# Bank layout, first-hop wave and flow-control counts of the seventeen-hop propagation phase

A Trainium2 kernel in raw Bass, reviewed for correctness before it was run.

## The reference

~~~python
import numpy as np
import jax
import jax.numpy as jnp
def _softmax(x, axis=-1):
    return jax.nn.softmax(x, axis=axis)
def _gelu(x):
    return jax.nn.gelu(x, approximate=True)
def _silu(x):
    return jax.nn.silu(x)
def _sigmoid(x):
    return jax.nn.sigmoid(x)
def _layernorm(x, axis=-1, eps=1e-05):
    m = jnp.mean(x, axis=axis, keepdims=True)
    v = jnp.var(x, axis=axis, keepdims=True)
    return (x - m) / jnp.sqrt(v + eps)
def _scatter_add(tgt, idx, src, axis=0):
    return tgt.at[idx].add(src)
def _segment_sum(src, seg, n):
    return jax.ops.segment_sum(src, seg, n)
kernel_name = 'mk_gnn_resnorm_d4_gnn_r16_1fafc5'
def setup_inputs(seed: int=0):
    np.random.seed(seed)
    _w = jnp.asarray
    def _rec_inputs():
        import jax
        import jax.numpy as jnp
        _gk = jax.random.key(seed)
        x = -0.0001006 + 1 * jax.random.normal(jax.random.fold_in(_gk, 1), (3125, 96), jnp.float32)
        _s = jax.random.randint(jax.random.fold_in(_gk, 2), (25000,), 0, 3125, jnp.int32)
        _d = jax.random.randint(jax.random.fold_in(_gk, 3), (25000,), 0, 3125, jnp.int32)
        _loop = jnp.arange(3125, dtype=jnp.int32)
        src = jnp.concatenate([_s, _d, _loop])
        dst = jnp.concatenate([_d, _s, _loop])
        _o = jnp.argsort(dst, stable=True)
        src = src[_o]
        dst = dst[_o]
        edge_attr_32 = 0.000196303 + 1.00016 * jax.random.normal(jax.random.fold_in(_gk, 11), (53125, 32), jnp.float32)
        return (x, src, dst, edge_attr_32)
    x, src, dst, edge_attr_32 = _rec_inputs()
    def _L0_gnn_setup():
        import jax, jax.numpy as jnp
        import numpy as np
        N_NODES = 3125
        N_FEAT = 96
        N_EDGES = 50000
        K_HOPS = 2
        key = jax.random.key(seed)
        k1, k2 = jax.random.split(key)
        x = jax.random.normal(k1, (N_NODES, N_FEAT), dtype=jnp.float32)
        edge_index = jax.random.randint(k2, (2, N_EDGES), 0, N_NODES, dtype=jnp.int64)
        return {'x': x, 'edge_index': edge_index}
    _L0_gnn_all = _L0_gnn_setup()
    _L0_gnn_in = {k: v for k, v in _L0_gnn_all.items() if k in ()}
    del _L0_gnn_all
    def _L1_gnn_setup():
        import jax, jax.numpy as jnp
        import numpy as np
        N, E = (3125, 50000)
        DIN = DOUT = 96
        DE = 32
        def _egnn_conv(x, src, dst, edge_attr, W_msg, W_edge, W_root, b):
            msg = x[src] @ W_msg + edge_attr @ W_edge
            agg = jax.ops.segment_max(msg, dst, num_segments=x.shape[0])
            agg = jnp.where(jnp.isneginf(agg), 0.0, agg)
            return agg + x @ W_root + b
        key = jax.random.key(seed)
        ks = jax.random.split(key, 10)
        rn = lambda k, sh, sc: jax.random.normal(k, sh, jnp.float32) * sc
        return {'X': rn(ks[0], (N, DIN), 1.0), 'edge_index': jax.random.randint(ks[1], (2, E), 0, N, jnp.int32), 'edge_attr': rn(ks[2], (E, DE), 1.0), 'W1_msg': rn(ks[3], (DIN, DOUT), DIN ** (-0.5)), 'W1_edge': rn(ks[4], (DE, DOUT), DE ** (-0.5)), 'W1_root': rn(ks[5], (DIN, DOUT), DIN ** (-0.5)), 'b1': jnp.zeros((DOUT,), jnp.float32), 'W2_msg': rn(ks[6], (DOUT, DOUT), DOUT ** (-0.5)), 'W2_edge': rn(ks[7], (DE, DOUT), DE ** (-0.5)), 'W2_root': rn(ks[8], (DOUT, DOUT), DOUT ** (-0.5)), 'b2': jnp.zeros((DOUT,), jnp.float32)}
    _L1_gnn_all = _L1_gnn_setup()
    _L1_gnn_in = {k: v for k, v in _L1_gnn_all.items() if k in ('W1_msg', 'W1_edge', 'W1_root', 'b1', 'W2_msg', 'W2_edge', 'W2_root', 'b2')}
    del _L1_gnn_all
    def _L2_gnn_setup():
        import jax, jax.numpy as jnp
        import numpy as np
        K = 16
        ALPHA = 0.1
        key = jax.random.key(seed)
        k1, k2 = jax.random.split(key)
        N, E, D = (3125, 50000, 96)
        x = jax.random.normal(k1, (N, D), dtype=jnp.float32)
        edge_index = jax.random.randint(k2, (2, E), 0, N, dtype=jnp.int64)
        return {'x': x, 'edge_index': edge_index}
    _L2_gnn_all = _L2_gnn_setup()
    _L2_gnn_in = {k: v for k, v in _L2_gnn_all.items() if k in ()}
    del _L2_gnn_all
    def _L3_gnn_setup():
        import jax, jax.numpy as jnp
        import numpy as np
        from jax.ops import segment_sum
        N_NODES = 3125
        N_EDGES = 50000
        D_IN = 96
        D_OUT = 96
        EPS = 1e-05
        def _gcn_conv(x, row, col, n, W, b):
            ones = jnp.ones(row.shape[0], dtype=x.dtype)
            deg = segment_sum(ones, col, num_segments=n)
            dinv = jnp.where(deg > 0, jax.lax.rsqrt(deg), 0.0)
            norm = dinv[row] * dinv[col]
            xw = x @ W
            msg = xw[row] * norm[:, None]
            return segment_sum(msg, col, num_segments=n) + b
        key = jax.random.key(seed)
        ks = jax.random.split(key, 9)
        return {'x': jax.random.normal(ks[0], (N_NODES, D_IN), dtype=jnp.float32), 'edge_index': jax.random.randint(ks[1], (2, N_EDGES), 0, N_NODES, dtype=jnp.int64), 'W1': jax.random.normal(ks[2], (D_IN, D_IN), dtype=jnp.float32) / np.sqrt(D_IN), 'b1': jax.random.normal(ks[3], (D_IN,), dtype=jnp.float32) * 0.1, 'gn_weight': 1.0 + 0.1 * jax.random.normal(ks[4], (D_IN,), dtype=jnp.float32), 'gn_bias': 0.1 * jax.random.normal(ks[5], (D_IN,), dtype=jnp.float32), 'gn_mean_scale': 1.0 + 0.1 * jax.random.normal(ks[6], (D_IN,), dtype=jnp.float32), 'W2': jax.random.normal(ks[7], (D_IN, D_OUT), dtype=jnp.float32) / np.sqrt(D_IN), 'b2': jax.random.normal(ks[8], (D_OUT,), dtype=jnp.float32) * 0.1}
    _L3_gnn_all = _L3_gnn_setup()
    _L3_gnn_in = {k: v for k, v in _L3_gnn_all.items() if k in ('W1', 'b1', 'gn_weight', 'gn_bias', 'gn_mean_scale', 'W2', 'b2')}
    del _L3_gnn_all
    return {'x': x, 'src': src, 'dst': dst, 'edge_attr_32': edge_attr_32, 'L1_gnn_W1_msg': _L1_gnn_in['W1_msg'], 'L1_gnn_W1_edge': _L1_gnn_in['W1_edge'], 'L1_gnn_W1_root': _L1_gnn_in['W1_root'], 'L1_gnn_b1': _L1_gnn_in['b1'], 'L1_gnn_W2_msg': _L1_gnn_in['W2_msg'], 'L1_gnn_W2_edge': _L1_gnn_in['W2_edge'], 'L1_gnn_W2_root': _L1_gnn_in['W2_root'], 'L1_gnn_b2': _L1_gnn_in['b2'], 'L3_gnn_W1': _L3_gnn_in['W1'], 'L3_gnn_b1': _L3_gnn_in['b1'], 'L3_gnn_gn_weight': _L3_gnn_in['gn_weight'], 'L3_gnn_gn_bias': _L3_gnn_in['gn_bias'], 'L3_gnn_gn_mean_scale': _L3_gnn_in['gn_mean_scale'], 'L3_gnn_W2': _L3_gnn_in['W2'], 'L3_gnn_b2': _L3_gnn_in['b2']}
def reference(x, src, dst, edge_attr_32, L1_gnn_W1_msg, L1_gnn_W1_edge, L1_gnn_W1_root, L1_gnn_b1, L1_gnn_W2_msg, L1_gnn_W2_edge, L1_gnn_W2_root, L1_gnn_b2, L3_gnn_W1, L3_gnn_b1, L3_gnn_gn_weight, L3_gnn_gn_bias, L3_gnn_gn_mean_scale, L3_gnn_W2, L3_gnn_b2):
    import jax
    import jax.numpy as jnp
    def _L0_gnn_ref(x, edge_index):
        import jax, jax.numpy as jnp
        import numpy as np
        N_NODES = 3125
        N_FEAT = 96
        N_EDGES = 50000
        K_HOPS = 2
        N = x.shape[0]
        loops = jnp.arange(N, dtype=edge_index.dtype)
        src = jnp.concatenate([edge_index[0], loops])
        dst = jnp.concatenate([edge_index[1], loops])
        ew = jnp.ones(src.shape[0], dtype=x.dtype)
        deg = jax.ops.segment_sum(ew, dst, num_segments=N)
        deg_inv_sqrt = jnp.where(deg > 0, jax.lax.rsqrt(deg), jnp.zeros_like(deg))
        norm = deg_inv_sqrt[src] * ew * deg_inv_sqrt[dst]
        def hop(h):
            return jax.ops.segment_sum(norm[:, None] * h[src], dst, num_segments=N)
        h = x
        for _ in range(K_HOPS):
            h = hop(h)
        return h
    def _L1_gnn_ref(X, edge_index, edge_attr, W1_msg, W1_edge, W1_root, b1, W2_msg, W2_edge, W2_root, b2):
        import jax, jax.numpy as jnp
        import numpy as np
        N, E = (3125, 50000)
        DIN = DOUT = 96
        DE = 32
        def _egnn_conv(x, src, dst, edge_attr, W_msg, W_edge, W_root, b):
            msg = x[src] @ W_msg + edge_attr @ W_edge
            agg = jax.ops.segment_max(msg, dst, num_segments=x.shape[0])
            agg = jnp.where(jnp.isneginf(agg), 0.0, agg)
            return agg + x @ W_root + b
        src, dst = (edge_index[0], edge_index[1])
        c1 = jax.nn.leaky_relu(_egnn_conv(X, src, dst, edge_attr, W1_msg, W1_edge, W1_root, b1))
        c2 = jax.nn.leaky_relu(_egnn_conv(c1, src, dst, edge_attr, W2_msg, W2_edge, W2_root, b2))
        return c2
    def _L2_gnn_ref(x, edge_index):
        import jax, jax.numpy as jnp
        import numpy as np
        K = 16
        ALPHA = 0.1
        N = x.shape[0]
        loop = jnp.arange(N, dtype=edge_index.dtype)
        row = jnp.concatenate([edge_index[0], loop])
        col = jnp.concatenate([edge_index[1], loop])
        deg = jax.ops.segment_sum(jnp.ones_like(col, dtype=x.dtype), col, num_segments=N)
        deg_inv_sqrt = jnp.where(deg > 0, jax.lax.rsqrt(jnp.maximum(deg, 1e-30)), 0.0)
        norm = (deg_inv_sqrt[row] * deg_inv_sqrt[col])[:, None]
        h = x
        for _ in range(K):
            h_neighbors = jax.ops.segment_sum(norm * h[row], col, num_segments=N)
            h = (1.0 - ALPHA) * h_neighbors + ALPHA * x
        return h
    def _L3_gnn_ref(x, edge_index, W1, b1, gn_weight, gn_bias, gn_mean_scale, W2, b2):
        import jax, jax.numpy as jnp
        import numpy as np
        from jax.ops import segment_sum
        N_NODES = 3125
        N_EDGES = 50000
        D_IN = 96
        D_OUT = 96
        EPS = 1e-05
        def _gcn_conv(x, row, col, n, W, b):
            ones = jnp.ones(row.shape[0], dtype=x.dtype)
            deg = segment_sum(ones, col, num_segments=n)
            dinv = jnp.where(deg > 0, jax.lax.rsqrt(deg), 0.0)
            norm = dinv[row] * dinv[col]
            xw = x @ W
            msg = xw[row] * norm[:, None]
            return segment_sum(msg, col, num_segments=n) + b
        n = x.shape[0]
        loops = jnp.arange(n, dtype=edge_index.dtype)
        row = jnp.concatenate([edge_index[0], loops])
        col = jnp.concatenate([edge_index[1], loops])
        h = _gcn_conv(x, row, col, n, W1, b1)
        mean = jnp.mean(h, axis=0)
        hc = h - gn_mean_scale * mean
        var = jnp.mean(hc * hc, axis=0)
        h = gn_weight * hc * jax.lax.rsqrt(var + EPS) + gn_bias
        h = jax.nn.relu(h)
        return _gcn_conv(h, row, col, n, W2, b2)
    edge_index = jnp.stack([src, dst])
    x = _layernorm(x + _L0_gnn_ref(x, edge_index), axis=-1)
    x = _layernorm(x + _L1_gnn_ref(x, edge_index, edge_attr_32, L1_gnn_W1_msg, L1_gnn_W1_edge, L1_gnn_W1_root, L1_gnn_b1, L1_gnn_W2_msg, L1_gnn_W2_edge, L1_gnn_W2_root, L1_gnn_b2), axis=-1)
    x = _layernorm(x + _L2_gnn_ref(x, edge_index), axis=-1)
    x = _layernorm(x + _L3_gnn_ref(x, edge_index, L3_gnn_W1, L3_gnn_b1, L3_gnn_gn_weight, L3_gnn_gn_bias, L3_gnn_gn_mean_scale, L3_gnn_W2, L3_gnn_b2), axis=-1)
    return x
_drawn_inputs = setup_inputs
def setup_inputs(seed=0):
    import zlib
    import numpy as np
    out = dict(_drawn_inputs(seed))
    spreads = {'L1_gnn_b1': (0.0, 0.1), 'L1_gnn_b2': (0.0, 0.267)}
    factors = {}
    for name, (base, spread) in spreads.items():
        noise = np.random.default_rng([zlib.crc32(name.encode()), seed]).standard_normal(out[name].shape)
        drawn = base * np.exp(spread * noise) if base else spread * noise
        out[name] = jnp.asarray(drawn.astype(out[name].dtype))
    for name, factor in factors.items():
        out[name] = (out[name] * factor).astype(out[name].dtype)
    return out
~~~

## The kernel before

This version passed the check below.

Parts that the change does not touch are left out, as marked.

~~~python
import concourse.bass as bass
from concourse import mybir
from contextlib import ExitStack, contextmanager
F32 = mybir.dt.float32
F16 = mybir.dt.float16
BF16 = mybir.dt.bfloat16
I32 = mybir.dt.int32
ALU = mybir.AluOpType
ACT = mybir.ActivationFunctionType
X_AXIS = mybir.AxisListType.X
N, F, E = 3125, 96, 53125
P = 125
T = N // P
C = E // P
SRC_MID = N // 2
YS = 16.0
LO = 2048.0
NEG = -3.0e38
MAGIC = 1.5 * 2.0 ** 23
W = 5
S = P // W
NW = N // W
Q = 128
GN = -(-NW // Q)
WIN = 125
HOT = P + 1
PADS = 3 * (E + 2 * WIN) // P
BW = 4
RB = 5
SPARE = 1800
PAD = 2000.0
TURN_AT = (1, 4, 5, 6)
DIGIT_AT = 8
STEPS_AT = 9
ATW = N + 3
BLK = 4
BANK = 512
G = 5
GE = G * P
HB = 7
WAVE = 2 * HB
HB_FIRST = 5
EPS = 1e-5
ET = 128
NE_T = 416
EP = NE_T * ET
CH = 104
GT = 4
GW = GT * ET
IT = 16
N_IT = NE_T // IT
FROM_POOL = 11
RESULTS_BEFORE = {0: (0, 1), 2: (2,), 4: (3,), 7: (4,)}
CHUNKS = tuple(range(3 * h, 3 * h + 3) for h in range(7)) + (range(21, 25),)
NC = len(CHUNKS)
SLOTS = (0, 3, 6, 9)
RING = 13
ACCS = 4
AHEAD = 3
EARLY = 2 * FROM_POOL
STATES_EARLY = 1
BACK_AT = -(-4 * N // 32) * 32
CUTS = (0, 6, 12, 18, 22, T)
N_STORED = 32 * (len(CUTS) - 1)
CLEARED = 16
AE = 4 * 32
HP = 80
NPREP = 50
DEEP = 3
PREP = 32 * E // (HP * NPREP)
WHOLE = P // 16 * 16
# ... lines 72 to 79 left out
def phase_semaphores(nc):
    made = []
    def sem(name):
        made.append(nc.alloc_semaphore(name=name))
# ... lines 84 to 87 left out
def build(nc, x, src, dst, src_cols, ea_t, w, out):
    top = ExitStack()
    with top:
        def keep(name, shape, dt):
            return top.enter_context(nc.sbuf_tensor(name, shape, dt))
        def sem(name):
            return top.enter_context(nc.semaphore(name))
        table = keep("counts", [128, T, ATW], F16)
        at = table[0:P, :, :]
        ident = keep("ident", [128, 128], F32)
        ident16 = keep("ident16", [128, 128], F16)
        dinv = keep("dinv", [P, T], F32)
        dinv_lo = keep("dinv_lo", [P, T], F32)
# ... lines 101 to 105 left out
        ev_d = nc.dram_tensor("edge_values", (2 * E + 2 * WIN, 3), F16).ap()
        start_d = nc.dram_tensor("window_starts", (1, GN * Q), I32).ap()
        mask_d = nc.dram_tensor("segment_mask", (1, EP), BF16).ap()
        src_d = nc.dram_tensor("sources", (1, EP), F16).ap()
        y_d = nc.dram_tensor("messages", (N, 2 * F), F16).ap()
        root_d = nc.dram_tensor("root_parked", (P, T, F), F32).ap()
        scan_d = nc.dram_tensor("running_max", (EP + 1, F), F32).ap()
        xs_d = nc.dram_tensor("state_parked", (P, T, F), F32).ap()
        ctx = dict(nc=nc, sem=sem, at=at, table=table, ident=ident, ident16=ident16, dinv=dinv, dinv_lo=dinv_lo, dsqrt=dsqrt,
                   has_in=has_in, end_idx=end_idx, ends=ends, start_d=start_d, ev_d=ev_d, mask_d=mask_d, src_d=src_d, y_d=y_d,
                   root_d=root_d, scan_d=scan_d, w=w, src_cols=src_cols)
        ctx["idx_all"] = keep("idx_all", [ET, NE_T], I32)
        ctx["ea_t"] = ea_t
        ctx["ea_d"] = nc.dram_tensor("attr_halves", (2, 32, E), F16).ap()
# ... lines 120 to 132 left out
        with ExitStack() as s1:
            ring_hot = s1.enter_context(nc.sbuf_tensor("conv_hot", [P, RING, (IT - FROM_POOL) * ET], F16))
# ... lines 135 to 149 left out
            result.state, result.parked, result.s_state = xs2, xs_d, [sem(f"c2r_state{g}") for g in range(T // G)]
            edge_conv(ctx, "c2", y, result, head, second.enter_context(phase_semaphores(nc)))
        xs = xs2
        keep("wide_and_state", [128, BACK_AT // 4 + T * F], F32)
# ... lines 154 to 165 left out
def build_counts(c, src, dst, xs, x):
    nc, at, table, ident, ident16 = c["nc"], c["at"], c["table"], c["ident"], c["ident16"]
    deg = c["deg"]
    with ExitStack() as st:
        sem = st.enter_context(phase_semaphores(nc))
        def sb(name, shape, dt=F32):
            return st.enter_context(nc.sbuf_tensor(f"b_{name}", shape, dt))
# ... lines 173 to 214 left out
        ring = st.enter_context(nc.psum_tensor("count_ps", [128, RB, BANK], F32))
        ps_key = st.enter_context(nc.psum_tensor("key_ps", [128, BANK], F32))
        ps_misc = st.enter_context(nc.psum_tensor("misc_ps", [128, BANK], F32))
        ps_deg = st.enter_context(nc.psum_tensor("deg_ps", [128, BANK], F32))
# ... lines 219 to 234 left out
        def bank_full(m):
            return pe_done(min(BW * m + BW, NW) - 1)
        def banks_by(t):
            return (S * (t + 1)) // BW
# ... lines 239 to 245 left out
        with nc.Block() as block:
            @block.sync
            def _(sp):
# ... lines 249 to 251 left out
                for i in range(GT):
                    n = min(CH, E // ET - i * CH)
                    sp.dma_start(by_tile[0:n, i, :], src[i * CH * ET:(i * CH + n) * ET].rearrange("(t p) -> t p", p=ET)).then_inc(s_cols, 16)
                sp.dma_start(by_tile[E // ET % CH:E // ET % CH + 1, GT - 1, 0:E % ET],
# ... lines 256 to 269 left out
                def on_window(r, t, j, n, m):
                    sp.wait_ge(s_added, m + 1)
                    sp.sem_inc(s_gate, 1)
                    begins = sp.value_load(start[0:1, bass.ds(n, 1)], min_val=0, max_val=E)
                    sp.dma_start(win[:, :], c["ev_d"][bass.ds(begins + (r * WIN + WIN), WIN), :]).then_inc(s_load, 16)
# ... lines 275 to 278 left out
            def _(pool):
# ... lines 280 to 307 left out
                for g in range(GN):
                    if g == GN - 1:
                        pool.wait_ge(s_padded, 16)
                    window(g)
                pool.sem_inc(s_asked, 1)
                pool.wait_ge(s_ceil, 6)
                def on_window(r, t, j, n, m):
# ... lines 315 to 317 left out
                    pool.wait_ge(s_step, 3 * m + 1)
                    pool.sem_inc(s_gate, 1)
                    pool.tensor_scalar(off25[:, :], off[:, :], float(T), None, ALU.mult).then_inc(s_step, 1)
                    pool.wait_ge(s_step, 3 * m + 2)
                    pool.tensor_tensor(hot_key[:, :], win[:, 1:2], off25[:, :], ALU.add).then_inc(s_step, 1)
                    pool.wait_ge(s_step, 3 * m + 3)
                    pool.sem_inc(s_gate, 1)
                    pool.tensor_scalar(hot_f[:, :], lane[0:WIN, 0:P], hot_key[:, :], None, ALU.is_equal)
                    pool.tensor_scalar(digit_f[:, P - W:P], lane[0:WIN, 0:W], off[:, :], None, ALU.is_equal)
                    pool.tensor_scalar(low_f[:, :], lane[0:WIN, :], lo_key[:, :], None, ALU.is_equal).then_inc(s_hot2, 1)
                pool.sem_inc(s_added, 1)
                rounds_and_windows(pool, on_window)
            @block.scalar
            def _(act):
# ... lines 332 to 349 left out
                act.wait_ge(s_ev, 1)
                for ps in (slice(0, WHOLE), slice(WHOLE, P)):
                    act.dma_start(ev_flat[0:3 * E].rearrange("(p c) -> p c", p=P)[ps, :],
                                  ev[ps, :, :].rearrange("p c a -> p (c a)")).then_inc(s_edges, 16)
                act.wait_ge(s_less, 1)
                for g in range(GN):
# ... lines 356 to 358 left out
                for m in range(n_banks):
                    if m in turn:
                        keys_of(turn[m])
                    if m * BW * W <= SPARE < (m + 1) * BW * W:
                        act.wait_ge(s_stored, 32)
                    n = min(BW, NW - m * BW) * W
                    act.wait_ge(s_pe, bank_full(m))
                    act.copy(at[:, :, m * BW * W:m * BW * W + n],
# ... lines 367 to 370 left out
            def _(pe):
# ... lines 372 to 380 left out
                def turn(g):
# ... lines 382 to 384 left out
                    if g:
                        pe.wait_ge(s_keys, g)
                    pe.matmul(lo, rows[:, g, :, 0], ident16[:, :], start=True, stop=True)
                    pe.matmul(key, rows[:, g, :, 1], ident16[:, :], start=True, stop=False)
                    pe.matmul(key, rows[:, g, :, 2], ident25[:, :], start=False, stop=False)
                    pe.matmul(key, minus[:, 0, :], bases, start=False, stop=True)
                    pe.matmul(off_ps, rows[:, g, :, 2], ident16[:, :], start=True, stop=False)
                    pe.matmul(off_ps, minus[:, 1, :], bases, start=False, stop=True).then_inc(s_turned, 1)
                def own(m):
                    lo, hi = m * BW * W, min((m + 1) * BW * W, N)
                    by_dst = ring[:, m % RB, 0:T * (hi - lo)].rearrange("p (d t) -> p t d", t=T)
                    for t in range(lo // P, (hi - 1) // P + 1):
                        a, b = max(lo, t * P), min(hi, (t + 1) * P)
                        last = pe.matmul(by_dst[:, t, a - lo:b - lo], ident16[0:P, :], ident16[0:P, a - t * P:b - t * P],
                                         start=False, stop=True, skip_group_check=True)
                    return last
                turn(0)
                for t in range(T):
                    pe.wait_ge(s_hot, t + 1)
                    for s in range(S):
                        n = t * S + s
                        m, w = divmod(n, BW)
                        if w == 0 and m >= RB:
                            pe.wait_ge(s_flush, m - RB + 1)
                        last = pe.matmul(ring[:, m % RB, w * P:(w + 1) * P], low[:, t % 2, s, :], hot[:, t % 2, s, 0:P],
# ... lines 410 to 434 left out
                pe.matmul(ps_misc[0:P, 0:T], tri[0:1, :], start_f[:, :], start=False, stop=True).then_inc(s_end, 1)
                stay_warm(pe, ps_key, ident16, 12)
            @block.vector
            def _(v):
# ... lines 439 to 448 left out
                ch(v.tensor_scalar(ident[:, :], lane[:, :], row_no[:, :], None, ALU.is_equal))
                v.tensor_copy(ident16[:, :], ident[:, :])
                v.tensor_scalar(ident25[:, :], ident[:, :], float(T), None, ALU.mult)
                v.tensor_scalar(tri[:, :], lane[0:P, 0:P], row_no[0:P, :], None, ALU.is_ge).then_inc(s_tri, 1)
                v.wait_ge(s_tri, 1)
                v.wait_ge(s_ids, 3)
                v.tensor_scalar(lo_dst[:, :], lo_dst[:, :], 0.5, None, ALU.subtract).then_inc(s_less, 1)
                v.sem_inc(s_ident, 1)
                v.wait_ge(s_dst, 32)
                ch(v.tensor_copy(first[:, :], di[:, 0:1]))
# ... lines 459 to 489 left out
                def ceiling():
# ... lines 491 to 496 left out
                    v.tensor_scalar(rounds[:, 0:1], most[:, :], 1.0, None, ALU.max)
                    yield v.tensor_scalar(rounds[:, 1:2], most[:, :], 1.0, float(T - 1), ALU.min, ALU.mult)
                    v.tensor_copy(further[:, 0:1], rounds[:, 0:1])
                    yield v.tensor_scalar(further[:, 1:2], rounds[:, 1:2], 1.0, None, ALU.add)
# ... lines 501 to 544 left out
                v.tensor_scalar(c["ends"][:, 0, :], ps_misc[0:P, 0:T], 1.0, 0.0, ALU.subtract, ALU.max)
def stay_warm(pe, bank, ident16, n):
    for _ in range(n):
        pe.matmul(bank[:, 0:128], ident16[:, :], ident16[:, :], start=True, stop=True, skip_group_check=True)
def row_vector(c, name, n):
    return c["w"][name].rearrange("(o f) -> o f", o=1).to_broadcast([n, F])
def hop_state(c, st, tag, teleports=True):
    nc = c["nc"]
    def sb(name, shape, dt):
        return st.enter_context(nc.sbuf_tensor(f"{tag}_{name}", shape, dt))
# ... lines 555 to 565 left out
class AttrHalves:
    def __init__(self, c, st, tag):
        def sb(name, dt):
            return st.enter_context(c["nc"].sbuf_tensor(f"{tag}_{name}", [HP, DEEP, PREP], dt))
        self.zeros = st.enter_context(c["nc"].sbuf_tensor(f"{tag}_zeros", [ET, GT * F], F32))
# ... lines 571 to 617 left out
class RowNorm:
    def __init__(self, c, st, tag, xs, sq, n=G):
# ... lines 620 to 622 left out
        self.mean, self.var, self.y, self.e = (
            st.enter_context(nc.sbuf_tensor(f"{tag}_{k}", [P, n], F32)) for k in ("mean", "var", "y", "e"))
# ... lines 625 to 647 left out
class TileNorm:
    def __init__(self, c, st, tag, xs, junk):
        self.xs, self.junk = xs, junk
        nc = c["nc"]
        self.total, self.less, self.sq = (st.enter_context(nc.sbuf_tensor(f"{tag}_{k}", [P, T], F32)) for k in ("total", "less", "sq"))
        self.var, self.y, self.e = (st.enter_context(nc.sbuf_tensor(f"{tag}_{k}", [P, G], F32)) for k in ("var", "y", "e"))
# ... lines 654 to 684 left out
def hops(c, tag, h, x0, keep, teleport, count, norm=None, bias=None, out=None, halves=None, later=False):
# ... lines 686 to 689 left out
    with ExitStack() as st:
        ps = st.enter_context(nc.psum_tensor(f"{tag}_ps", [128, banks, BANK], F32))
        idle = st.enter_context(nc.psum_tensor(f"{tag}_idle", [128, BANK], F32))
# ... lines 693 to 701 left out
        with nc.Block() as block:
# ... lines 703 to 708 left out
            def _(sp):
# ... lines 710 to 713 left out
                if out is not None:
                    for g in range(NG):
                        sp.wait_ge(s_out, g + 1)
                        for ps in (slice(0, WHOLE), slice(WHOLE, P)):
                            sp.dma_start(out[ps, g * G:(g + 1) * G, :], norm[ps, g * G:(g + 1) * G, :]).then_inc(s_stored, 16)
                    if not later:
                        sp.wait_ge(s_stored, 32 * NG)
# ... lines 721 to 749 left out
            def _(act):
# ... lines 751 to 757 left out
                def one(hop, t, n, last_hop):
                    b = t % banks
                    act.wait_ge(s_pe, n)
                    act.wait_ge(s_w, n)
                    act.activation(clo[:, b, :], ps[0:P, b, F:2 * F], ACT.Copy, scale=cl[:, t:t + 1]).then_inc(s_clo, 1)
                    if not last_hop:
                        if xa is not None:
# ... lines 765 to 836 left out
def node_product(c, tag, xs, w1, w2=None, bias=None, hs=None, first=None, y16=None, conv=None, parked=None, head=None):
# ... lines 838 to 843 left out
    with ExitStack() as st:
        def sb(name, shape, dt=F32):
            return st.enter_context(nc.sbuf_tensor(f"{tag}_{name}", shape, dt))
# ... lines 847 to 857 left out
        pt = st.enter_context(nc.psum_tensor(f"{tag}_pt", [128, 3, BANK], F32))
        py = st.enter_context(nc.psum_tensor(f"{tag}_py", [128, 4, BANK], F32))
        idle = st.enter_context(nc.psum_tensor(f"{tag}_idle", [128, BANK], F32))
# ... lines 861 to 864 left out
        NT = len(turns)
# ... lines 866 to 871 left out
        with nc.Block() as block:
            @block.sync
            def _(sp):
# ... lines 875 to 878 left out
                if w2:
# ... lines 880 to 884 left out
                    for a, b in zip(cuts, cuts[1:]):
                        sp.wait_ge(s_o, -(-b // per))
                        for ps in (slice(0, WHOLE), slice(WHOLE, P)):
                            sp.dma_start(yv[ps, a:b, :], y[ps, a:b, :]).then_inc(head.s_y, 16)
                    if parked:
                        sp.wait_ge(*parked)
# ... lines 891 to 937 left out
            def _(act):
# ... lines 939 to 970 left out
                if w2:
                    def park(a, z):
                        act.wait_ge(s_o, -(-z // per))
                        for ps in (slice(0, WHOLE), slice(WHOLE, P)):
                            act.dma_start(c["root_d"][ps, a:z, :], root[ps, a:z, :]).then_inc(head.s_root, 16)
                    done, left = 0, list(zip(cuts, cuts[1:]))
                    for b, r in enumerate(batches):
                        while done < NT and needed_by(done, b):
                            copy(done)
                            done += 1
# ... lines 981 to 983 left out
                        act.activation(y[:, r.start:r.stop, 0:F], of(r, slice(0, F)), ACT.Copy, scale=YS).then_inc(s_hi, 1)
                        if b >= 2 and left[0][1] <= batches[b - 2].stop:
                            park(*left.pop(0))
                    for a, z in left:
# ... lines 988 to 995 left out
            def _(v):
# ... lines 997 to 1024 left out
                for b, r in enumerate(batches):
                    for group in RESULTS_BEFORE.get(b, ()) if conv else ():
                        conv.vector(v, ch, group)
                    if head and b == 3:
                        head.vector(v, wf)
                    if w2:
# ... lines 1031 to 1038 left out
class LastWeights:
    def __init__(self, c, st, tag, w, first, bias):
        def sb(name, shape):
            return st.enter_context(c["nc"].sbuf_tensor(f"{tag}_{name}", shape, F32))
# ... lines 1043 to 1051 left out
class ConvHead:
    def __init__(self, c, st):
        def sb(name, shape, dt):
            return st.enter_context(c["nc"].sbuf_tensor(f"head_{name}", shape, dt))
        TE = (IT - FROM_POOL) * ET
# ... lines 1057 to 1075 left out
    def gpsimd(self, pool):
        pool.sem_inc(self.s_off, 1)
        pool.iota(self.lane[:, :], pattern=[[0, 1]], base=0, channel_multiplier=-1,
                  allow_small_or_imprecise_dtypes=True).then_inc(self.s_init, 1)
# ... lines 1080 to 1090 left out
def edge_conv(c, tag, y, result, head, sem, ends=False):
    nc, ident, ident16, ea_d = c["nc"], c["ident"], c["ident16"], c["ea_d"]
    idx_all = c["idx_all"]
    TAKEN = IT - FROM_POOL
    TE = TAKEN * ET
    NB = -(-TAKEN // 2)
    last_it = N_IT - 1
    LEFT = E - (EP - GW)
    LEFT_TAKEN = E - (EP - TE)
    by_dma = [list(range(g * GT, min(g * GT + GT, FROM_POOL))) for g in range(-(-FROM_POOL // GT))]
    from_dma = [min(GT, max(0, FROM_POOL - g * GT)) for g in range(GT)]
    with ExitStack() as st:
        def sb(name, shape, dt):
            return st.enter_context(nc.sbuf_tensor(f"{tag}_{name}", shape, dt))
# ... lines 1105 to 1117 left out
        msg = st.enter_context(nc.psum_tensor(f"{tag}_msg", [128, 2, BANK], F32))
        acc = st.enter_context(nc.psum_tensor(f"{tag}_taken", [128, ACCS, BANK], F32))
        tr = st.enter_context(nc.psum_tensor(f"{tag}_tr", [128, 2, BANK], F32))
# ... lines 1121 to 1132 left out
        with nc.Block(no_gpsimd_drain=True) as block:
            @block.sync
            def _(sp):
# ... lines 1136 to 1147 left out
                for i in range(N_IT):
# ... lines 1149 to 1152 left out
                    for g in range(GT):
                        load_group(i, g, LEFT if i == last_it and g == GT - 1 else GW)
                        if g == 1 and i + 2 < N_IT:
                            head.load_srcs(sp, i + 2, LEFT_TAKEN if i + 2 == last_it else TE)
                sp.wait_ge(s_pair, NB * N_IT)
                result.early(sp)
            @block.gpsimd
            def _(pool):
                for s in (s_msg, s_scan, s_tr, s_back):
                    pool.sem_inc(s, GT)
                for s in s_st:
                    pool.sem_inc(s, 16)
                pool.wait_ge(head.s_y, N_STORED)
                def room(i, j):
# ... lines 1167 to 1183 left out
                if ends:
                    pool.wait_ge(s_none, 17)
                pool.sem_inc(s_gate, 1)
                for k in range(2):
                    for g, tiles in enumerate(by_dma):
                        early = [k * FROM_POOL + j for j in tiles if k * FROM_POOL + j < EARLY]
                        if early:
                            stored = pool.value_load(need[0:1, early[-1]:early[-1] + 1], min_val=32, max_val=16 * (N_IT * GT // 2 + 1))
                            pool.wait_ge(s_msg, (N_IT - 2 + k) * GT + g + 1 + GT)
                            pool.sem_inc(s_gate, 1)
                            for parity in range(2):
                                pool.wait_ge(s_st[parity], stored)
                                pool.sem_inc(s_gate, 1)
                            for t in early:
                                result.gather(pool, t)
            @block.tensor
            def _(pe):
                def messages(i, g):
# ... lines 1202 to 1210 left out
                    for j in range(GT):
                        t = g * GT + j
                        to = msg[0:F, k, j * ET:(j + 1) * ET]
                        row = gat[:, i % 2, t, :] if t < FROM_POOL else taken_rows(t - FROM_POOL, 1)[:, 0, :]
                        pe.matmul(to, row[:, 0:F], ident16[:, :], start=False, stop=False)
                        last = pe.matmul(to, row[:, F:2 * F], ident16[:, :], start=False, stop=(j == GT - 1))
                    last.then_inc(s_msg, 1)
                def take(i, h):
# ... lines 1219 to 1221 left out
                    def one(k, j):
                        t = chunk[k]
                        return pe.matmul(acc[:, (NB * i + j // 2) % ACCS, j % 2 * (2 * F):(j % 2 + 1) * (2 * F)],
                                         hot[:, slot + k, j * ET:(j + 1) * ET], y[:, t, :],
                                         start=(t == 0 and j % 2 == 0), stop=(t == T - 1), skip_group_check=True)
                    if 0 < h < NC - 1:
                        for k in range(len(chunk)):
                            for j in range(TAKEN):
                                last = one(k, j)
                    else:
                        for b in range(NB):
                            if h == 0 and b == 0 and i >= 2:
                                pe.wait_ge(s_evac, NB * (i - 1))
                            if h == 0 and b > 0 and i >= 1:
                                pe.wait_ge(s_evac, NB * (i - 1) + b)
                            for j in range(2 * b, min(2 * b + 2, TAKEN)):
                                for k in range(len(chunk)):
                                    last = one(k, j)
# ... lines 1240 to 1254 left out
                pe.wait_ge(head.s_we, 2)
                stay_warm(pe, tr[:, 0, :], ident16, 12)
                takes(0, *range(NC))
                for i in range(N_IT):
# ... lines 1259 to 1273 left out
            def _(v):
                def one_hots(i, *chunks):
                    for h in chunks if i < N_IT else ():
                        v.wait_ge(s_off, i + 2)
                        if h >= len(SLOTS):
                            v.wait_ge(s_took, i * (NC - 1) + h - len(SLOTS) + 1)
                        elif i and h < len(SLOTS) - 1:
                            v.wait_ge(s_took, (i - 1) * (NC - 1) + h + len(SLOTS) + 1)
                        elif i:
# ... lines 1283 to 1330 left out
            def _(act):
                def evacuate(i):
                    act.wait_ge(s_msg, i * GT + GT)
                    for b in range(NB):
                        n = min(2, TAKEN - 2 * b)
                        act.wait_ge(s_pair, NB * i + b + 1)
                        act.activation(taken_rows(2 * b, n),
# ... lines 1338 to 1365 left out
class ConvResult:
# ... lines 1367 to 1377 left out
            eng.wait_ge(s, 16 * 2 * N_IT + 16)
    def gpsimd(self, pool):
        self.stored(pool)
        for t in range(EARLY, T):
            self.gather(pool, t)
    def load_state(self, sp, g):
        for ps in (slice(0, WHOLE), slice(WHOLE, P)):
            sp.dma_start(self.state[ps, g * G:(g + 1) * G, :], self.parked[ps, g * G:(g + 1) * G, :]).then_inc(self.s_state[g], 16)
    def early(self, sp):
        for g in range(STATES_EARLY if self.state is not None else 0):
            self.load_root(sp, g)
            self.load_state(sp, g)
    def load_root(self, sp, g):
        for ps in (slice(0, WHOLE), slice(WHOLE, P)):
            sp.dma_start(self.root[ps, g * G:(g + 1) * G, :], self.c["root_d"][ps, g * G:(g + 1) * G, :]).then_inc(self.s_root[g], 16)
    def vector(self, v, ch, g):
        res, root = (a[0:P, g * G:(g + 1) * G, :] for a in (self.res, self.root))
        v.wait_ge(self.s_root[g], 32)
        v.wait_ge(self.s_maxima[g], 16 * G)
        ch(v.tensor_tensor(root, root, res, ALU.add))
        ch(v.scalar_tensor_tensor(res, root, 0.01, root, ALU.mult, ALU.max))
        v.sem_inc(self.s_ready, 1)
def sixteen_and_one(c, tag, h, conv, norm, keep, teleport, count, last):
    nc, sem, at = c["nc"], c["sem"], c["at"]
    u, uf, xa, clo, cf, cl, cf_next, cl_next = (h[n] for n in ("u", "uf", "xa", "clo", "cf", "cl", "cf_next", "cl_next"))
    NG = T // G
    with ExitStack() as st:
        ps = st.enter_context(nc.psum_tensor(f"{tag}_ps", [128, HB, BANK], F32))
        idle = st.enter_context(nc.psum_tensor(f"{tag}_idle", [128, BANK], F32))
        s_ch, s_pre, s_prehi, s_cl, s_xa = (sem(f"{tag}_{n}") for n in ("ch", "pre", "prehi", "cl", "xa"))
        s_pe, s_clo, s_w, s_uf, s_hi, s_u, s_next = (sem(f"{tag}_{n}") for n in ("pe", "clo", "w", "uf", "hi", "u", "next"))
        rn = RowNorm(c, st, f"{tag}_r", norm, clo[:, 0:G, :])
        tn = TileNorm(c, st, f"{tag}_n", norm, xa)
        def group(g):
            return slice(g * G, (g + 1) * G)
        def place(hop, t):
            if hop == 0 and t < WAVE:
                return t // 2, t % 2 * 2 * F
            return (hop * T + t) % HB, 0
        def result(hop, t, half):
            bank, at_col = place(hop, t)
            return ps[0:P, bank, at_col + half * F:at_col + (half + 1) * F]
        with nc.Block() as block:
            @block.gpsimd
            def _(pool):
                pool.sem_inc(s_w, HB)
                conv.gpsimd(pool)
            @block.sync
            def _(sp):
                for g in range(STATES_EARLY, NG):
                    conv.load_root(sp, g)
                    if g == STATES_EARLY:
                        conv.stored(sp)
                    conv.load_state(sp, g)
                last.sync(sp)
            @block.tensor
            def _(pe):
                def product(hop, t, k):
                    bank, at_col = place(hop, t)
                    return pe.matmul(ps[:, bank, at_col:at_col + 2 * F], at[:, k, t * P:t * P + 128], u[hop % 2][:, k, :],
                                     start=(k == 0 and at_col == 0), stop=(k == T - 1), skip_group_check=True)
                def wave():
                    for g in range(NG):
                        stay_warm(pe, idle, c["ident16"], 8 if g else 280)
                        pe.wait_ge(s_u, g * G + G)
                        for t in range(WAVE):
                            if g == 0 and t < HB:
                                pe.wait_ge(s_w, t + 1)
                            for k in range(g * G, g * G + G):
                                last = product(0, t, k)
                            if g == NG - 1 and t % 2:
                                last.then_inc(s_pe, 2)
                    for t in range(WAVE, T):
                        pe.wait_ge(s_w, min(t + 1, HB + 2 * (t - WAVE) + 2))
                        for k in range(T):
                            last = product(0, t, k)
                        last.then_inc(s_pe, 1)
                wave()
                for hop in range(1, count + 1):
                    by_group = HB if hop == count else 0
                    for g in range(NG if by_group else 0):
                        pe.wait_ge(s_u, hop * T + g * G + G)
                        for t in range(HB):
                            if g == 0:
                                pe.wait_ge(s_w, hop * T + t + 1)
                            for k in range(g * G, g * G + G):
                                last = product(hop, t, k)
                            if g == NG - 1:
                                last.then_inc(s_pe, 1)
                    for t in range(by_group, T):
                        pe.wait_ge(s_w, hop * T + t + 1)
                        for k in range(T):
                            if t == 0:
                                pe.wait_ge(s_u, hop * T + k + 1)
                            last = product(hop, t, k)
                        last.then_inc(s_pe, 1)
            @block.scalar
            def _(act):
                def high(g, n):
                    act.wait_ge(s_pre, n)
                    act.activation(u[0][:, group(g), 0:F], uf[:, group(g), :], ACT.Copy, scale=1.0 / LO).then_inc(s_prehi, 1)
                conv.stored(act)
                for g in range(NG):
                    rn.scalar(act, g)
                    if g:
                        high(g - 1, g)
                high(NG - 1, NG)
                act.activation(xa, uf[:, :, :], ACT.Copy, scale=teleport).then_inc(s_xa, 1)
                act.wait_ge(s_cl, 2)
                for hop in range(count + 1):
                    for t in range(T):
                        n = hop * T + t + 1
                        b = (n - 1) % HB
                        act.wait_ge(s_pe, n)
                        act.wait_ge(s_w, n)
                        act.activation(clo[:, b, :], result(hop, t, 1), ACT.Copy,
                                       scale=(cl if hop < count else cl_next)[:, t:t + 1]).then_inc(s_clo, 1)
                        if hop < count - 1:
                            act.wait_ge(s_uf, n)
                            act.activation(u[(hop + 1) % 2][:, t, 0:F], uf[:, t, :], ACT.Copy, scale=1.0 / LO).then_inc(s_hi, 1)
                        elif hop == count - 1:
                            if t >= 1:
                                tn.total_of(act, t - 1)
                            if t >= 2:
                                tn.squares_of(act, t - 2)
                            if t >= G + 2 and t % G == 2:
                                tn.root_of(act, t // G - 1)
                            if t >= G + 3 and t % G == 3:
                                high(t // G - 1, NG + t // G)
                    if hop == count - 1:
                        tn.total_of(act, T - 1)
                        tn.squares_of(act, T - 2)
                        tn.squares_of(act, T - 1)
                        tn.root_of(act, NG - 1)
                        high(NG - 1, 2 * NG)
            @block.vector
            def _(v):
                ch = Chain(v, s_ch)
                dinv = c["dinv"]
                def scaled(g):
                    v.tensor_tensor(uf[:, group(g), :], norm[:, group(g), :], bc(c["dinv_lo"][:, group(g)], F), ALU.mult).then_inc(s_pre, 1)
                def low(g, n):
# ... lines 1520 to 1522 left out
                for g in range(NG + 1):
                    if g < NG:
                        conv.vector(v, ch, g)
                    if g == 0:
                        conv.stored(v)
                        for to, low_to, by in ((cf, cl, keep), (cf_next, cl_next, 1.0)):
                            ch(v.scalar_tensor_tensor(to[:, :], dinv[:, :], LO * by, dinv[:, :], ALU.mult, ALU.mult))
                            v.tensor_scalar(low_to[:, :], to[:, :], 1.0 / LO, None, ALU.mult).then_inc(s_cl, 1)
                    if g:
                        rn.spread(v, ch, g - 1)
                    if g < NG:
                        v.wait_ge(conv.s_state[g], 32)
                        rn.centre(v, ch, g, conv.res[0:P, group(g), :])
                    if g:
                        ch(rn.scale(v, ch, g - 1))
                        scaled(g - 1)
                    if g >= 2:
                        low(g - 2, g - 1)
                low(NG - 1, NG)
                v.wait_ge(s_cl, 2)
                for hop in range(count + 1):
                    for t in range(T):
                        n = hop * T + t + 1
                        b = (n - 1) % HB
                        v.wait_ge(s_clo, n)
                        v.scalar_tensor_tensor(uf[:, t, :], result(hop, t, 0), (cf if hop < count else cf_next)[:, t:t + 1],
                                               clo[:, b, :], ALU.mult, ALU.add).then_inc(s_w, 1)
                        v.wait_ge(s_w, n + HB)
                        if hop == count:
                            v.tensor_scalar(uf[:, t, :], uf[:, t, :], c["dsqrt"][:, t:t + 1], None, ALU.mult)
                            continue
                        v.tensor_tensor(uf[:, t, :], uf[:, t, :], xa[:, t, :], ALU.add).then_inc(s_uf, 1)
                        if hop < count - 1:
                            v.wait_ge(s_hi, n)
                            v.scalar_tensor_tensor(u[(hop + 1) % 2][:, t, F:2 * F], u[(hop + 1) % 2][:, t, 0:F], -LO,
                                                   uf[:, t, :], ALU.mult, ALU.add).then_inc(s_u, 1)
                            continue
                        v.wait_ge(s_uf, n)
                        v.scalar_tensor_tensor(norm[:, t, :], uf[:, t, :], c["dsqrt"][:, t:t + 1], norm[:, t, :],
                                               ALU.mult, ALU.add).then_inc(tn.s_x, 1)
                        if t >= 1:
                            tn.mean_of(v, t - 1)
                        if t >= G + 1 and t % G == 1:
                            tn.var_of(v, t // G - 1)
                        if t >= G + 2 and t % G == 2:
                            ch(tn.finish(v, ch, t // G - 1))
                            scaled(t // G - 1)
                        if t >= G + 3 and t % G == 3:
                            low(t // G - 1, NG + t // G)
                    if hop == count - 1:
                        tn.mean_of(v, T - 1)
                        tn.var_of(v, NG - 1)
                        ch(tn.finish(v, ch, NG - 1))
                        scaled(NG - 1)
                        low(NG - 1, 2 * NG)
_WEIGHTS = {"W1_msg": "L1_gnn_W1_msg", "W1_edge": "L1_gnn_W1_edge", "W1_root": "L1_gnn_W1_root", "b1": "L1_gnn_b1",
# ... lines 1579 to 1581 left out
def kernel(**inputs):
# ... lines 1583 to 1596 left out
    aps = {n: nc.dram_tensor("in_" + n, a.shape, mybir.dt.from_np(a.dtype), kind="ExternalInput").ap()
           for n, a in arrays.items()}
    out = nc.dram_tensor("out_x", (N, F), F32, kind="ExternalOutput").ap()
# ... lines 1600 to 1603 left out
~~~

## The change

The propagation phase kept seven PSUM banks for hop products and reserved the eighth for warm-up matmuls. This version makes all eight banks one tensor, lets the warm-up matmuls write the last bank before it is needed, and widens the first-hop wave from 14 to 16 destination tiles, two per bank. The warm-up bursts between later groups are dropped, since the wider wave gives TensorE more work per group. The waits on `s_w` are rebased to the new bank count, while the `clo` ring keeps its depth of seven.

~~~diff
--- before.py
+++ after.py
@@ -37,9 +37,10 @@
 BANK = 512
 G = 5
 GE = G * P
 HB = 7
-WAVE = 2 * HB
+BANKS = HB + 1
+WAVE = 2 * BANKS
 HB_FIRST = 5
 EPS = 1e-5
 ET = 128
 NE_T = 416
@@ -1401,10 +1402,10 @@
     nc, sem, at = c["nc"], c["sem"], c["at"]
     u, uf, xa, clo, cf, cl, cf_next, cl_next = (h[n] for n in ("u", "uf", "xa", "clo", "cf", "cl", "cf_next", "cl_next"))
     NG = T // G
     with ExitStack() as st:
-        ps = st.enter_context(nc.psum_tensor(f"{tag}_ps", [128, HB, BANK], F32))
-        idle = st.enter_context(nc.psum_tensor(f"{tag}_idle", [128, BANK], F32))
+        ps = st.enter_context(nc.psum_tensor(f"{tag}_ps", [128, BANKS, BANK], F32))
+        idle = ps[:, HB, :]
         s_ch, s_pre, s_prehi, s_cl, s_xa = (sem(f"{tag}_{n}") for n in ("ch", "pre", "prehi", "cl", "xa"))
         s_pe, s_clo, s_w, s_uf, s_hi, s_u, s_next = (sem(f"{tag}_{n}") for n in ("pe", "clo", "w", "uf", "hi", "u", "next"))
         rn = RowNorm(c, st, f"{tag}_r", norm, clo[:, 0:G, :])
         tn = TileNorm(c, st, f"{tag}_n", norm, xa)
@@ -1412,16 +1413,16 @@
             return slice(g * G, (g + 1) * G)
         def place(hop, t):
             if hop == 0 and t < WAVE:
                 return t // 2, t % 2 * 2 * F
-            return (hop * T + t) % HB, 0
+            return (hop * T + t) % BANKS, 0
         def result(hop, t, half):
             bank, at_col = place(hop, t)
             return ps[0:P, bank, at_col + half * F:at_col + (half + 1) * F]
         with nc.Block() as block:
             @block.gpsimd
             def _(pool):
-                pool.sem_inc(s_w, HB)
+                pool.sem_inc(s_w, BANKS)
                 conv.gpsimd(pool)
             @block.sync
             def _(sp):
                 for g in range(STATES_EARLY, NG):
@@ -1437,19 +1438,20 @@
                     return pe.matmul(ps[:, bank, at_col:at_col + 2 * F], at[:, k, t * P:t * P + 128], u[hop % 2][:, k, :],
                                      start=(k == 0 and at_col == 0), stop=(k == T - 1), skip_group_check=True)
                 def wave():
                     for g in range(NG):
-                        stay_warm(pe, idle, c["ident16"], 8 if g else 280)
+                        if g == 0:
+                            stay_warm(pe, idle, c["ident16"], 280)
                         pe.wait_ge(s_u, g * G + G)
                         for t in range(WAVE):
-                            if g == 0 and t < HB:
+                            if g == 0 and t < BANKS:
                                 pe.wait_ge(s_w, t + 1)
                             for k in range(g * G, g * G + G):
                                 last = product(0, t, k)
                             if g == NG - 1 and t % 2:
                                 last.then_inc(s_pe, 2)
                     for t in range(WAVE, T):
-                        pe.wait_ge(s_w, min(t + 1, HB + 2 * (t - WAVE) + 2))
+                        pe.wait_ge(s_w, min(t + 1, BANKS + 2 * (t - WAVE) + 2))
                         for k in range(T):
                             last = product(0, t, k)
                         last.then_inc(s_pe, 1)
                 wave()
@@ -1488,9 +1490,9 @@
                     for t in range(T):
                         n = hop * T + t + 1
                         b = (n - 1) % HB
                         act.wait_ge(s_pe, n)
-                        act.wait_ge(s_w, n)
+                        act.wait_ge(s_w, n + BANKS - HB)
                         act.activation(clo[:, b, :], result(hop, t, 1), ACT.Copy,
                                        scale=(cl if hop < count else cl_next)[:, t:t + 1]).then_inc(s_clo, 1)
                         if hop < count - 1:
                             act.wait_ge(s_uf, n)
@@ -1546,9 +1548,9 @@
                         b = (n - 1) % HB
                         v.wait_ge(s_clo, n)
                         v.scalar_tensor_tensor(uf[:, t, :], result(hop, t, 0), (cf if hop < count else cf_next)[:, t:t + 1],
                                                clo[:, b, :], ALU.mult, ALU.add).then_inc(s_w, 1)
-                        v.wait_ge(s_w, n + HB)
+                        v.wait_ge(s_w, n + BANKS)
                         if hop == count:
                             v.tensor_scalar(uf[:, t, :], uf[:, t, :], c["dsqrt"][:, t:t + 1], None, ALU.mult)
                             continue
                         v.tensor_tensor(uf[:, t, :], uf[:, t, :], xa[:, t, :], ALU.add).then_inc(s_uf, 1)
~~~

## The check

The check is the build for the chip, then a run in the instruction-level simulator with its race detector on. The run must end, and the outputs must be finite and agree with the reference within bounds. The ways it can end:

A. it passes
B. a data race: two accesses to the same memory (SBUF, PSUM or DRAM) that nothing orders, a PSUM bank conflict among them
C. a semaphore race: a wait that different increments can meet, or an increment or clear that is not ordered with a wait and can change what the wait sees
D. deadlock or hang: instructions wait on each other for ever, whether the build finds the cycle, the simulator stops, or the run times out
E. NaN or inf turns up in an output or on the way
F. wrong values: finite, but they differ from the reference by more than the check allows
G. a read of memory that was never written or still holds another tile's data, or an access out of bounds
H. the build refuses the kernel: no space, an operand or instruction that the hardware rules do not allow, or a check of the builder such as low-precision accumulation
I. the chip stops the program with an error

## The review, before the run

**PSUM space and the aliased bank.** `ps` is now `[128, BANKS, BANK]`, which is 8 × 2 KiB per partition. The old `ps` and `idle` together took the same eight banks, so space is unchanged.

`idle = ps[:, HB, :]` is a slice that `stay_warm` slices again. `edge_conv` already does this with `stay_warm(pe, tr[:, 0, :], ident16, 12)`.

The 280 warm-up matmuls run once, at `g == 0`, ahead of every product on the same in-order engine. No other engine touches bank 7 until tiles 14 and 15 are published through `s_pe`.

The warm-up leaves written bits on columns 0–127 of bank 7. Tile 14 has `at_col == 0`, so its `k == 0` matmul carries `start` and clears the whole bank. Tile 15 follows at columns 192–383 with clear bits and overwrites. The Trainium skill's PSUM page describes this idiom of one `start` per bank with disjoint columns.

**Bank reuse in the wave.** `s_w` equals 8 from Pool plus one per evacuated tile. The PE wait is `min(t + 1, BANKS + 2 * (t - WAVE) + 2)`.
- t=16 reuses bank 0 (tiles 0, 1) and waits for 10 = 8+2.
- t=17 reuses bank 1 (tiles 2, 3) and waits for 12.
- t=22 reuses bank 6 (tiles 12, 13) and waits for 22 = 8+14.
- t=23 reuses bank 7 (tiles 14, 15) and waits for 24 = 8+16.
- t=24 returns to bank 0, last held by tile 16, and waits for min(25, 26) = 25 = 8+17.

All are exact. `s_w` also covers ScalarE's read, because VectorE evacuates only after `s_clo`.

**Later hops.** Index i = hop·25+t uses bank i % 8 and follows i−8. It needs 8+(i−7) = i+1, which is the existing `hop * T + t + 1`. At hop 1, t=0, i=25 is bank 1, previously tile 17, which the non-wave formula also puts in bank 1. The seam is consistent.

**Last hop.** `by_group = HB` keeps seven accumulations open in seven distinct banks of eight. For t=6 the wait is 407, or 399 evacuations. Those belong to hop 15, whose products PE has already issued, so nothing is circular. Tile 7 goes to bank 7 and waits for 408, which is all 400 earlier evacuations.

**The `clo` ring.** It is still indexed `(n - 1) % HB`. ScalarE at n overwrites the slot of n−7, whose reader raises `s_w` to 8+n−7 = n+1. That is `n + BANKS - HB`. VectorE's own wait becomes `n + BANKS`, the value after its n-th increment.

**Semaphore counts and mixed producers.** Pool adds 8 once. PE's first waits (1 to 8) and ScalarE's waits for n=1..7 (2 to 8) are met by Pool alone. VectorE cannot increment until PE has passed its waits and the chain `s_pe`, `s_clo` has run. From n=8 the waits need VectorE increments. `s_pe` receives 8 × 2 from the wave plus 9 × 1, which is 25.

**Deadlock.** ScalarE's first wait is 2 against 8 available. Hop 1 needs `s_u` up to 50, which comes from hop 0 tiles already issued.

**`u` and `uf` reuse.** Writes to `u[(hop + 1) % 2]` follow `s_pe >= n`, so PE has finished the previous hop whatever the bank count. `uf` reuse is ordered by `s_hi`, `s_clo` and the `s_prehi` handshake, which are untouched.

**Bank conflicts.** Outside the wave, ScalarE and VectorE work on indices fewer than eight apart, in different banks. Inside it, ScalarE may read tile 1 while VectorE reads tile 0 in the same bank. The passing version did this for seven pairs and this one does it for eight, so no new kind of overlap appears.

**Numerics.** The k order of every accumulation is unchanged. Column ranges end at 384 of 512.

**Removed warm-up bursts.** They carried no wait or increment, so no ordering is lost.

The place that deserves least trust is the pair-packed wave with bank 7 shared by warm-up and products. A use of `WAVE` in code not shown would be the other exposure. Every count there closes.

A 93%, B 3%, C 1%, D 1%, E 0.3%, F 0.7%, G 0.3%, H 0.5%, I 0.2%.

Forecast: A.

## The result

The version passed the check. It also gave the right result on a Trainium2 chip.

## Which parts matter

Each of these was run through the same check:

- the change without its part at lines 1405 to 1406 (from `ps = st.enter_context(nc.psum_tensor(f"{tag}_ps", [128, HB, BANK], F32`) of the kernel before: was refused by the build ("IndexError: index 7 for dimension 1 is out of range [0, 7) for [128, 7, 512]. Note bass does not support negative indexing. /   line 1434, in sixteen_and_one: @block.tensor /   line 1457, in _: wave()")
- the change without its part at lines 1416 to 1423 (from `return (hop * T + t) % HB, 0`) of the kernel before: deadlocked ("DeadlockException: Deadlock detected! / simulate(): machine quiescent with 52 timeline(s) still parked — deadlock: /   core 0 I-25498: parked on DeviceAcquire { device: Engine { engine: PE, component: WAIT_STAGE }, role: OTHER, parts: DeviceParts { mask: 65535, mode: 0 } }")
- the change without its part at lines 1492 to 1550 (from `act.wait_ge(s_w, n)`) of the kernel before: failed with a data race ("RaceCondition: Single-core race (core 0) / READ(l2_uf) without proper synchronization with prior op WRITE(l2_uf) which is DVE instruction #1974, but this READ is only synchronized with DVE instructions through #1973. / Prior Instruction I-39249 : DVE TensorScalarPtr wait:S[l2_clo]>=1 out=[dt.float32@l2_uf_set:[[2400, 125], [1, 96]]] in=[dt.float32@l2_ps_set:[[4096, 125], [1, 96]], dt.float32@l2_cf_set:[[25, 125], [1, 1]], dt.float32@l2_wide_4858_set+2400:[[3125, 125], [1, 96]]] op0=AluOpType.mult reverse0=False op1=AluOpType.add reverse1=False apply_tran")

## Why

**Eight banks in one tensor.** `place` now returns `(hop * T + t) % BANKS`, and its wave half `t // 2` runs to 7, so bank 7 must be inside `ps`. The run without lines 1405 to 1406 kept a seven-bank `ps`. The build refused it with "index 7 for dimension 1 is out of range [0, 7)", in `wave()`.

**The seed from Pool.** `pool.sem_inc(s_w, BANKS)` gives eight free banks.
- In `wave()`, at g = 0, PE waits `pe.wait_ge(s_w, t + 1)` for t below 8, so up to 8. No tile has been published yet: in the group loop `s_pe` rises only `if g == NG - 1 and t % 2`.
- The run without lines 1416 to 1423 seeds 7 and deadlocked. In code order PE passes t = 0 to 6 and stops at t = 7, needing 8.
- The eighth count must come from VectorE's evacuation. That stands behind `v.wait_ge(s_clo, n)`, then ScalarE's `act.wait_ge(s_pe, n)`, then PE's later group 4.
- That run also restored the old modulus. By these counts the seed alone is enough to stop PE. The printed report names PE but no semaphore value.

**VectorE's wait on its own write.** After its n-th increment `s_w` is 8 + n, which is exactly `v.wait_ge(s_w, n + BANKS)`.
- The run without lines 1492 to 1550 put back `n + HB`. At n = 1 that asks for 8, which Pool alone supplies, so the wait orders nothing.
- The report shows this: a READ of `l2_uf` not ordered after the DVE write carrying `wait:S[l2_clo]>=1`, which is hop 0, t = 0. In the code the next reader is the add of `xa`, on the same engine.

**The `clo` ring of seven.** Slot reuse at n needs the reader of n − 7 done, so `s_w` at 8 + n − 7 = n + 1. That is `act.wait_ge(s_w, n + BANKS - HB)`.
- With eight banks PE may run one tile further ahead than the ring is deep, so after hop 0 `s_pe` no longer implies this by itself.
- In most hops `act.wait_ge(s_uf, n)` also covers it. In the last hop, from tile 7 on, no other wait that covers it is visible. The third run reverted this line too, but its report concerns `l2_uf`; the line alone was not run.

**Bank reuse.** Tile 16 takes bank 0 from tiles 0 and 1 and waits for min(17, 10) = 10, which is two evacuations. Tile 23 waits for 24, which is sixteen. Tile 24 waits for 25, which frees tile 16. Keeping `HB` in that minimum would ask 9 for tile 16 and could leave tile 1 unread (not run).

**Warm-up in bank 7.** The 280 warm-up matmuls precede every product on PE. The Trainium skill's PSUM page says a first matmul of a group clears the written bits of the whole bank for the quadrants it writes. Tile 14's `start` does so, and tile 15 overwrites its own clear columns. Keeping the old eight warm-up matmuls for later groups would overwrite part of tile 14's open sum and clear the bits under tile 15 (not run).

**Not settled.** No run isolates the removed bursts, the `min` formula, the new modulus or the ScalarE wait. Whether the wider wave is faster is not shown.

## On a chip

The Trainium skill's PSUM page says that two engines on one bank and quadrant at once, even both reading, raise an error on the chip, and that wrong accumulation bits give wrong numbers with no error, so engine timing and the bits matter there. This version did give the right result on a Trainium2 chip. Whether every timing would do so rests on the waits in the code, not on that run.

## The review in hindsight

The forecast was right. The deciding step was to recount every `s_w` wait against the new seed. The lines "That is `n + BANKS - HB`" and "the value after its n-th increment" fix the two constants at 1492 and 1550, and "PE's first waits (1 to 8)" shows why the seed must be 8. The deadlock and the race in the reduced versions fall where those counts say.

One statement is wrong: "Inside it, ScalarE may read tile 1 while VectorE reads tile 0 in the same bank." It was closed only by "The passing version did this". In hop 0 ScalarE meets `act.wait_ge(s_uf, n)` in each trip before it reads the next tile. VectorE raises `s_uf` only after `v.wait_ge(s_w, n + BANKS)`, so its PSUM read of tile 0 is finished before ScalarE begins tile 1. VectorE's own read follows `s_clo`, so the two engines take turns. The suspicion could have been closed by code instead of by an earlier pass.

The review gave both depths, eight banks and seven `clo` slots, but did not say that PE can now run one tile further ahead than the `clo` ring is deep. That is why ScalarE's wait carries real weight in the last hop. Its arithmetic there was nevertheless right.

## What to carry to other kernels

When a ring grows, recount every wait on its semaphore, including an engine's wait on its own write: a larger seed can satisfy the old constant before the write happens, and here that was a data race. A seed smaller than the largest count awaited before the first release can happen is a deadlock, as seven against eight was. When warm-up matmuls share a PSUM bank with real groups, check that none comes while a group there is open or its result is still unread, since a starting matmul overwrites its columns and clears the written bits of the whole bank for the quadrants it writes.
